# A change to a kernel

A Trainium2 kernel in raw Bass. Each change is traced through the code before it is run; then its result is given, and at the end why.

## The inputs

From the reference program:

~~~python
kernel_name = 'mk_adaln_d1_jaxref_r8_0735a8'
_drawn_inputs = setup_inputs
def setup_inputs(seed: int=0):
    np.random.seed(seed)
    _w = jnp.asarray
    def _L0_attn_setup():
        import jax, jax.numpy as jnp
        import numpy as np
        B, T, D = (4, 512, 128)
        def _ssm(v, A, C):
            decay = jax.nn.sigmoid(A)
            vT = jnp.swapaxes(v, 0, 1)
            def step(h, vt):
                h = decay * h + vt
                return (h, h)
            h0 = jnp.zeros(vT.shape[1:], dtype=v.dtype)
            _, hs = jax.lax.scan(step, h0, vT)
            return jnp.swapaxes(hs, 0, 1) * C
        key = jax.random.key(seed)
        ks = jax.random.split(key, 7)
        s_in = 1.0 / np.sqrt(D)
        return {'x': jax.random.normal(ks[0], (B, T, D), dtype=jnp.float32), 'W_in': jax.random.uniform(ks[1], (D, 2 * D), jnp.float32, -s_in, s_in), 'b_in': jax.random.uniform(ks[2], (2 * D,), jnp.float32, -s_in, s_in), 'A': jax.random.normal(ks[3], (D,), dtype=jnp.float32), 'C': jax.random.normal(ks[4], (D,), dtype=jnp.float32), 'W_out': jax.random.uniform(ks[5], (D, D), jnp.float32, -s_in, s_in), 'b_out': jax.random.uniform(ks[6], (D,), jnp.float32, -s_in, s_in)}
    _L0_attn_in = _L0_attn_setup()
    def _L0_ffn_setup():
        import jax, jax.numpy as jnp
        import numpy as np
        THRESHOLD = 0.1
        key = jax.random.key(seed)
        k1, k2, k3 = jax.random.split(key, 3)
        B, S, D, E = (4, 512, 128, 8)
        inputs = jax.random.normal(k1, (B, S, D), dtype=jnp.float32)
        gate_w = jax.random.normal(k2, (D, E), dtype=jnp.float32) * 0.02
        gate_b = jnp.zeros((E,), dtype=jnp.float32)
        expert_w = jax.random.normal(k3, (E, D, D), dtype=jnp.float32) * 0.02
        expert_b = jnp.zeros((E, D), dtype=jnp.float32)
        return {'inputs': inputs, 'gate_w': gate_w, 'gate_b': gate_b, 'expert_w': expert_w, 'expert_b': expert_b}
    _L0_ffn_in = _L0_ffn_setup()
    _L0_c = _w((lambda *s: np.random.randn(*s).astype(np.float32) * 0.05)(8, 128))
    _L0_wmod = _w((lambda *s: np.random.randn(*s).astype(np.float32) * 0.05)(128, 6 * 128) * 128 ** (-0.5))
    _d = {'L0_attn_x': _L0_attn_in['x'], 'L0_attn_W_in': _L0_attn_in['W_in'], 'L0_attn_b_in': _L0_attn_in['b_in'], 'L0_attn_A': _L0_attn_in['A'], 'L0_attn_C': _L0_attn_in['C'], 'L0_attn_W_out': _L0_attn_in['W_out'], 'L0_attn_b_out': _L0_attn_in['b_out'], 'L0_ffn_gate_w': _L0_ffn_in['gate_w'], 'L0_ffn_gate_b': _L0_ffn_in['gate_b'], 'L0_ffn_expert_w': _L0_ffn_in['expert_w'], 'L0_ffn_expert_b': _L0_ffn_in['expert_b'], 'L0_c': _L0_c, 'L0_wmod': _L0_wmod}
    _x0 = _d['L0_attn_x']
    _d['L0_attn_x'] = jax.random.normal(jax.random.fold_in(jax.random.key(seed), 1), (8, 1024, 128), dtype=_x0.dtype)
    del _x0
    return _d
def setup_inputs(seed=0):
    import zlib
    import numpy as np
    out = dict(_drawn_inputs(seed))
    spreads = {'L0_ffn_gate_b': (0.0, 0.8), 'L0_ffn_expert_b': (0.0, 0.777)}
    factors = {'L0_attn_b_in': 3.692, 'L0_attn_b_out': 4.289, 'L0_ffn_gate_w': 4.616}
    for name, (base, spread) in spreads.items():
        noise = np.random.default_rng([zlib.crc32(name.encode()), seed]).standard_normal(out[name].shape)
        drawn = base * np.exp(spread * noise) if base else spread * noise
        out[name] = jnp.asarray(drawn.astype(out[name].dtype))
    for name, factor in factors.items():
        out[name] = (out[name] * factor).astype(out[name].dtype)
    return out
~~~

## The kernel

This version passes the check below. Parts that the changes do not touch are left out, as marked.

~~~python
from contextlib import ExitStack
import concourse.bass as bass
from concourse import mybir
I32 = mybir.dt.int32
F32 = mybir.dt.float32
F32R = mybir.dt.float32r
BF16 = mybir.dt.bfloat16
ALU = mybir.AluOpType
ACT = mybir.ActivationFunctionType
AX = mybir.AxisListType
P = 128
TILES = 4
GROUP = TILES * P
LN_EPS = 1e-5
THRESHOLD = 0.1
GATE_FLOOR = 0.25
RSQRT_SEED = float(0x5F1FFFF9)
RSQRT_C, RSQRT_D = 0.703952253, 2.38924456
LAST_SCALE = 0.375
SLOTS = 4
RING = 4
HALVES = 8
DVE_HALF = 7
PART = 32
def adaln_kernel(nc, x_d, w_in_d, b_in_d, a_d, c_skip_d, w_out_d, b_out_d, gate_w_d, gate_b_d,
                 expert_w_d, expert_b_d, cond_d, wmod_d, out_d):
    batches, seq, d = x_d.shape
    experts = gate_w_d.shape[1]
# ... lines 29 to 31 left out
    TE = TILES * experts
    first_looped, looped = 1, groups - SLOTS
    x_g = x_d.rearrange("b t d -> (b t) d").rearrange("(g j p) d -> g p j d", j=TILES, p=P)
    out_g = out_d.rearrange("b t d -> (b t) d").rearrange("(g j p) d -> g p j d", j=TILES, p=P)
    with ExitStack() as ctx:
        def sb(name, shape, dt=F32):
            return ctx.enter_context(nc.sbuf_tensor(name, shape, dt))
        def bank(name):
            return ctx.enter_context(nc.psum_tensor(name, [P, 512], F32))
        def sem(name):
            return ctx.enter_context(nc.semaphore(name))
        ident = sb("ident", [P, P])
        w_in = sb("w_in", [P, 2 * P])
        wmod = sb("wmod", [P, 6 * P])
        w_out = sb("w_out", [P, P])
        w_outc = sb("w_outc", [P, P])
        w_outg = sb("w_outg", [P, batches, P])
        gate_w = sb("gate_w", [P, experts])
        gate_b = sb("gate_b", [1, TE])
        gate_b_rest = sb("gate_b_rest", [1, TE])
        gate_b_mid = sb("gate_b_mid", [1, TE])
        gate_b_parts = sb("gate_b_parts", [3 * PART, TE], BF16)
# ... lines 54 to 56 left out
        expert_b = sb("expert_b", [3 * TE, TILES * P])
        expert_b_parts = sb("expert_b_parts", [3 * TE, TILES * P], F32R)
        cond = sb("cond", [batches, P])
        cond_tanh = sb("cond_tanh", [batches, P])
# ... lines 61 to 63 left out
        a_col = sb("a_col", [P, 1])
        c_col = sb("c_col", [P, 1])
        c_half = sb("c_half", [P, 1])
        b_gate = sb("b_gate", [P, 1])
        b_gate_half = sb("b_gate_half", [P, 1])
        decay = sb("decay", [P, 1])
        a_tanh = sb("a_tanh", [P, 1])
        b_v_row = sb("b_v_row", [1, P])
        b_out_row = sb("b_out_row", [batches, P])
        res_row = sb("res_row", [1, P])
        res_rows = sb("res_rows", [batches, P])
        res_row_mid = sb("res_row_mid", [1, P])
        res_rows_mid = sb("res_rows_mid", [batches, P])
        b_v_parts = sb("b_v_parts", [3 * PART, P], BF16)
        ones_bf = sb("ones_bf", [3 * PART, GROUP], BF16)
        gab_parts = sb("gab_parts", [3 * PART, P], BF16)
        pick_bf = sb("pick_bf", [3 * PART, batches, P], BF16)
        pick = sb("pick", [batches, batches, P])
        g_abs = sb("g_abs", [batches, 2 * P])
        g_sign = sb("g_sign", [batches, 2 * P])
        g_rows = sb("g_rows", [batches, 2 * P])
        gb_all = sb("gb_all", [P, batches, P])
        x_in = sb("x_in", [P, SLOTS, GROUP])
# ... lines 87 to 119 left out
        ring = [bank(f"ring{r}") for r in range(RING)]
        bank_a = bank("bank_a")
        bank_b = bank("bank_b")
        bank_v = bank("bank_v")
        bank_g = bank("bank_g")
        cond_in = sem("cond_in")
        early_in = sem("early_in")
        late_in = sem("late_in")
        bias_in = sem("bias_in")
        zeroed = sem("zeroed")
        ident_zero = sem("ident_zero")
        ident_ready = sem("ident_ready")
        lo_ready = sem("lo_ready")
        tanh_ready = sem("tanh_ready")
        silu_ready = sem("silu_ready")
        hi_ready = sem("hi_ready")
        gb_ready = sem("gb_ready")
        picks_ready = sem("picks_ready")
        silu2_ready = sem("silu2_ready")
        mod_ready = sem("mod_ready")
        guarded = sem("guarded")
        v_bias_ready = sem("v_bias_ready")
        gate_b_ready = sem("gate_b_ready")
        outw_ready = sem("outw_ready")
        bias_parts_ready = sem("bias_parts_ready")
        prep_step = sem("prep_step")
        silu_t_done = sem("silu_t_done")
        mod_done = sem("mod_done")
        ga_done = sem("ga_done")
        gb_done = sem("gb_done")
        x_loaded = sem("x_loaded")
        x_ready = sem("x_ready")
        bn1_done = sem("bn1_done")
# ... lines 153 to 190 left out
        def steps(eng, step, first, last):
            for s in range(first, first_looped):
                step(s, 0)
            with eng.Fori(0, looped // SLOTS) as i:
                for s in range(first_looped, first_looped + SLOTS):
                    step(s, i)
            for s in range(first_looped + looped, last + 1):
                step(s, 0)
        def wait_apart(eng, *waits):
            waits = [(semaphore, v if isinstance(v, int) else eng.to_reg(v)) for semaphore, v in waits]
            eng.wait_ge(ident_ready, 1)
            for semaphore, value in waits:
                eng.wait_ge(semaphore, value)
        def tile(buf, slot, j):
            return buf[:, slot, j * P:(j + 1) * P]
        def by_tile(ap):
            return ap.rearrange("p (j n) -> p j n", j=TILES)
        def slot_of(buf, g):
            if isinstance(g, int):
                return by_tile(buf[:, g % SLOTS, :])
            return buf[:, bass.ds(g % SLOTS, 1), :].rearrange("p s (j n) -> p (s j) n", j=TILES)
        @block.sync
        def _(sp):
            def arrived(g):
                sp.wait_ge(x_loaded, 16 * (g + 1))
                sp.sem_inc(x_ready, 1)
            def load(g):
                sp.dma_start(slot_of(x_in, g), x_g[g]).then_inc(x_loaded, 16)
            def refill(g):
                wait_apart(sp, (x1_ready, g + 1))
                sp.dma_start(slot_of(x_in, g), x_g[g + SLOTS]).then_inc(x_loaded, 16)
                arrived(g + SLOTS)
            def store(g):
                wait_apart(sp, (out_ready, g + 1))
                sp.dma_start(out_g[g], slot_of(x1, g)).then_inc(out_sent, 16)
                sp.wait_ge(out_sent, 16 * (g + 1))
                sp.sem_inc(x1_free, 1)
            load(0)
            sp.sem_inc(x1_free, SLOTS)
            sp.sem_inc(mix_ready, 1)
            sp.dma_start(cond[:, :], cond_d).then_inc(cond_in, 16)
            sp.dma_start(wmod[:, :], wmod_d).then_inc(cond_in, 16)
            sp.dma_start(w_in[:, :], w_in_d).then_inc(early_in, 16)
            for g in range(1, SLOTS):
                arrived(g - 1)
                load(g)
            arrived(SLOTS - 1)
            head = 3
            for g in range(head):
                refill(g)
            with sp.Fori(0, groups - SLOTS - head) as g:
                store(g)
                refill(g + head)
            sp.sem_inc(x_ready, 2)
            with sp.Fori(groups - SLOTS - head, groups) as g:
                store(g)
            sp.wait_ge(out_sent, 16 * groups)
        @block.gpsimd
        def _(pool):
            nc.gpsimd.memset(ident[:, :], 0.0).then_inc(ident_zero, 1)
            nc.gpsimd.memset(expert_b[:, :], 0.0).then_inc(zeroed, 1)
            pool.wait_ge(ident_zero, 1)
            nc.gpsimd.affine_select(out=ident[:, :], in_=ident[:, :], compare_op=ALU.not_equal,
                                    fill=1.0, base=0, pattern=[[-1, P]],
                                    channel_multiplier=1).then_inc(ident_ready, 1)
            nc.gpsimd.memset(b_v_parts[:, :], 0.0)
            nc.gpsimd.memset(gab_parts[:, :], 0.0)
            nc.gpsimd.memset(gate_b_parts[:, :], 0.0)
            nc.gpsimd.memset(ones_bf[:, :], 1.0)
            nc.gpsimd.memset(pick_bf[:, :, :], 0.0).then_inc(zeroed, 1)
            def norm(src, slot_src, dst, pair, col):
                for j in range(TILES):
                    last = nc.gpsimd.tensor_scalar(
                        tile(dst, pair % 2, j), tile(src, slot_src, j),
                        neg_mean[:, pair % 2, col + j:col + j + 1],
                        rstd[:, pair % 2, col + j:col + j + 1], ALU.add, ALU.mult)
                return last
            def fold(g, t, q):
                for k in (2 * t, 2 * t + 1):
                    pool.wait_ge(e_used[k % RING], 2 * g + k // RING + 1 + 2 * q)
                nc.gpsimd.tensor_tensor(z[:, g % 2, t, 0:4, :], z[:, g % 2, t, 0:4, :],
                                        z[:, g % 2, t, 4:8, :], ALU.add).then_inc(pair_added, 1)
            def step(s, i):
                q = SLOTS * i
                g1, g0, gt = s + 1, s, s - 1
                E, T = 0 <= g0 < groups, 0 <= gt < groups
# ... lines 277 to 292 left out
                if T:
# ... lines 294 to 297 left out
                    nc.gpsimd.tensor_tensor(
                        mix_g[:, gt % 2], mix[:, gt % 2],
                        gb_all[:, bass.ds(b, 1), :].to_broadcast([P, TILES, P]),
                        ALU.mult).then_inc(mixg_ready, 1)
                if E:
                    pool.wait_ge(pair_added, 4 * g0 + 2 + 4 * q)
                    nc.gpsimd.tensor_tensor(z[:, g0 % 2, 0:2, 0:2, :], z[:, g0 % 2, 0:2, 0:2, :],
                                            z[:, g0 % 2, 0:2, 2:4, :], ALU.add).then_inc(pair_added, 1)
                if s == -3:
                    pool.wait_ge(hi_ready, 1)
                    nc.gpsimd.tensor_tensor(expert_w_lo[:, :], expert_w[:, :],
                                            expert_w_hi[:, :].bitcast(F32),
                                            ALU.subtract).then_inc(lo_ready, 1)
            steps(pool, step, -3, groups)
        @block.scalar
        def _(act):
            def column(v):
                return v.rearrange("(p o) -> p o", o=1)
            def row(v):
                return v.rearrange("(o n) -> o n", o=1)
            act.dma_start(a_col[:, :], column(a_d)).then_inc(early_in, 16)
            act.dma_start(b_gate[:, :], column(b_in_d[P:2 * P])).then_inc(early_in, 16)
            act.dma_start(c_col[:, :], column(c_skip_d)).then_inc(early_in, 16)
            act.dma_start(b_v_row[:, :], row(b_in_d[0:P])).then_inc(early_in, 16)
            act.dma_start(b_out_row[:, :], row(b_out_d).to_broadcast([batches, P])).then_inc(early_in, 16)
            act.dma_start(w_out[:, :], w_out_d).then_inc(late_in, 16)
            act.dma_start(gate_w[:, :], gate_w_d).then_inc(late_in, 16)
            act.dma_start(gate_b[:, :].rearrange("o (j e) -> o j e", j=TILES),
                          row(gate_b_d).unsqueeze(1).to_broadcast([1, TILES, experts])).then_inc(late_in, 16)
            for h in range(2):
                act.dma_start(
                    expert_w[:, h * 512:(h + 1) * 512].rearrange("p (e n) -> p e n", e=4),
                    expert_w_d[4 * h:4 * h + 4].rearrange("e d n -> d e n")).then_inc(late_in, 16)
            act.wait_ge(cond_in, 32)
            act.wait_ge(early_in, 16 * 6)
            nc.scalar.activation(cond_tanh[:, :], cond[:, :], ACT.Tanh, scale=0.5)
            nc.scalar.activation(a_tanh[:, :], a_col[:, :], ACT.Tanh, scale=0.5)
            nc.scalar.mul(b_gate_half[:, :], b_gate[:, :], 0.5)
            nc.scalar.mul(c_half[:, :], c_col[:, :], 0.5).then_inc(tanh_ready, 1)
            act.wait_ge(silu_t_done, 1)
            nc.scalar.mul(silu_t[:, :], bank_a[:, 0:batches], 0.5).then_inc(silu_ready, 1)
            act.wait_ge(zeroed, 1)
            for part in range(3):
                for t in range(TILES):
                    r = part * TE + t * experts
                    act.dma_start(expert_b[r:r + experts, t * P:(t + 1) * P], expert_b_d).then_inc(bias_in, 16)
            def late_prep():
                act.wait_ge(late_in, 16 * 5)
                nc.scalar.copy(expert_w_hi[:, :], expert_w[:, :]).then_inc(hi_ready, 1)
                act.wait_ge(bias_in, 16 * 3 * TILES)
                nc.scalar.copy(expert_b_parts[:, :], expert_b[:, :]).then_inc(hi_ready, 1)
                act.wait_ge(gb_done, 1)
                for h in range(2):
                    last = nc.scalar.copy(gb_all[:, 4 * h:4 * h + 4, :],
                                          ring[2 + h][:, :].rearrange("p (b n) -> p b n", b=4))
                last.then_inc(gb_ready, 1)
            def mod(k, b):
                return mod_cols[:, k, bass.ds(b, 1)]
            def weigh(g0, k, q):
                r, t, h = k % RING, k // 2, k % 2
                act.wait_ge(e_ready[r], 2 * g0 + k // RING + 1 + 2 * q)
                for e in range(4 * h, 4 * h + 4):
                    last = nc.scalar.activation(
                        z[:, g0 % 2, t, e, :], ring[r][:, (e % 4) * P:(e % 4 + 1) * P], ACT.Copy,
                        scale=wts[:, g0 % 2, t, e:e + 1])
                last.then_inc(e_used[r], 1)
            def step(s, i):
# ... lines 365 to 367 left out
                A, B, E, T = 0 <= g2 < groups, 0 <= g1 < groups, 0 <= g0 < groups, 0 <= gt < groups
# ... lines 369 to 418 left out
        def _(dve):
            vec = nc.vector
            made = [0]
            def prep(ins):
                made[0] += 1
                ins.then_inc(prep_step, 1)
                dve.wait_ge(prep_step, made[0])
            def split_rows(src, rest, mid, dst, n):
                prep(vec.tensor_copy(dst[0:n, :], src))
                prep(vec.tensor_tensor(rest, src, dst[0:n, :], ALU.subtract))
                prep(vec.tensor_copy(dst[PART:PART + n, :], rest))
                prep(vec.tensor_copy(mid, dst[PART:PART + n, :]))
                prep(vec.tensor_tensor(rest, rest, mid, ALU.subtract))
                return vec.tensor_copy(dst[2 * PART:2 * PART + n, :], rest)
            def picks():
                one_hot = ident[0:batches, 0:batches].unsqueeze(2).to_broadcast([batches, batches, P])
                dve.wait_ge(ident_ready, 1)
                vec.tensor_copy(pick[:, :, :], one_hot)
                dve.wait_ge(zeroed, 2)
                for part in range(3):
                    last = vec.tensor_copy(pick_bf[PART * part:PART * part + batches, :, :], one_hot)
                last.then_inc(picks_ready, 1)
            def modulation():
                dve.wait_ge(mod_done, 1)
                for k, plus in ((0, 0.0), (1, 1.0), (2, 0.0), (3, 1.0)):
                    last = vec.tensor_scalar(mod_cols[:, k, :], bank_b[:, k * batches:(k + 1) * batches],
                                             plus, None, ALU.add)
                last.then_inc(mod_ready, 1)
                dve.wait_ge(mod_done, 2)
                rows = bank_v[0:batches, 0:2 * P]
                prep(vec.tensor_scalar(g_sign[:, :], rows, 0.0, 2.0, ALU.is_ge, ALU.mult))
                prep(vec.tensor_scalar(g_sign[:, :], g_sign[:, :], -1.0, None, ALU.add))
                prep(vec.tensor_tensor(g_abs[:, :], g_sign[:, :], rows, ALU.mult))
                vec.scalar_tensor_tensor(out=g_rows[:, :], in0=g_abs[:, :], scalar=GATE_FLOOR,
                                         in1=g_sign[:, :], op0=ALU.max, op1=ALU.mult).then_inc(guarded, 1)
            def v_bias():
                prep(vec.tensor_scalar(decay[:, :], a_tanh[:, :], 0.5, 0.5, ALU.mult, ALU.add))
                split_rows(b_v_row[:, :], res_row[:, :], res_row_mid[:, :], b_v_parts, 1) \
                    .then_inc(v_bias_ready, 1)
            def out_weights():
                dve.wait_ge(late_in, 16 * 5)
                split_rows(gate_b[:, :], gate_b_rest[:, :], gate_b_mid[:, :], gate_b_parts, 1) \
                    .then_inc(gate_b_ready, 1)
                prep(vec.tensor_scalar(w_outc[:, :], w_out[:, :], c_half[:, 0:1], None, ALU.mult))
                dve.wait_ge(ga_done, 1)
                for h in range(2):
                    vec.tensor_tensor(w_outg[:, 4 * h:4 * h + 4, :],
                                      ring[h][:, :].rearrange("p (b n) -> p b n", b=4),
                                      w_outc[:, :].unsqueeze(1).to_broadcast([P, 4, P]), ALU.mult)
                prep(vec.tensor_tensor(res_rows[:, :], g_rows[:, 0:P], b_out_row[:, :], ALU.mult))
                split_rows(res_rows[:, :], res_rows[:, :], res_rows_mid[:, :], gab_parts, batches) \
                    .then_inc(outw_ready, 1)
            def bias_parts():
                dve.wait_ge(hi_ready, 2)
                low = slice(2 * TE, 3 * TE)
                vec.tensor_tensor(expert_b_parts[low, :], expert_b[low, :],
                                  expert_b_parts[low, :].bitcast(F32), ALU.subtract) \
                    .then_inc(bias_parts_ready, 1)
            def stats(buf, g, bn, j):
                return vec.bn_stats(bn[:, j, :], tile(buf, g % SLOTS, j))
            ROOT = 9
# ... lines 480 to 515 left out
            ROUTER, ROUTER_ALL = 6, 10
            def router(n, g, q):
                def before(k):
                    dve.wait_ge(router_step, ROUTER * g + k + ROUTER * q)
# ... lines 520 to 565 left out
            def weigh_last(n, g, q):
                if n == 0:
                    dve.wait_ge(e_ready[3], 2 * g + 2 + 2 * q)
                    dve.wait_ge(e_used[2], 2 * g + 2 + 2 * q)
                ins = vec.scalar_tensor_tensor(
                    out=z[:, g % 2, 3, n, :], in0=ring[3][:, n * P:(n + 1) * P],
                    scalar=wts[:, g % 2, 3, 4 + n:5 + n], in1=z[:, g % 2, 3, n, :],
                    op0=ALU.mult, op1=ALU.add)
                if n == 3:
                    ins.then_inc(e_used[3], 1)
            def step(s, i):
                q = SLOTS * i
                g2, g1, g0, gt = s + 2, s + 1, s, s - 1
                A, B, E, T = 0 <= g2 < groups, 0 <= g1 < groups, 0 <= g0 < groups, 0 <= gt < groups
                next_norm = 0 <= g2 + 2 < groups
                more_x = 0 <= g2 + 3 < groups
                def x_stats(j):
                    if more_x:
                        if j == 0:
                            dve.wait_ge(x_ready, g2 + 4 + q)
                        ins = stats(x_in, g2 + 3, bn1, j)
                        if j == TILES - 1:
                            ins.then_inc(bn1_done, 1)
                if A:
                    dve.wait_ge(gate_done, g2 + 1 + q)
                    dve.wait_ge(scan_done, g2 + 1 + q)
                    vec.scalar_tensor_tensor(out=y_t[:, g2 % 2, :], in0=gate_th[:, g2 % 2, :], scalar=1.0,
                                             in1=hs[:, g2 % 2, :], op0=ALU.add,
                                             op1=ALU.mult).then_inc(y_ready, 1)
                if T:
                    dve.wait_ge(pair_added, 4 * gt + 3 + 4 * q)
# ... lines 597 to 600 left out
                    vec.tensor_reduce(mix[:, gt % 2, 2:4, :],
                                      z[:, gt % 2, 2:4, 0:4, :].rearrange("p t e n -> p t n e"),
                                      AX.X, ALU.add).then_inc(mix_step, 1)
                if g2 == 0:
                    out_weights()
                if g1 == 0:
                    bias_parts()
                if A:
                    dve.wait_ge(o_ready, g2 + 1 + q)
                    dve.wait_ge(x1_free, g2 + 1 + q)
                    vec.tensor_tensor(x1[:, g2 % SLOTS, :], bank_a[:, :], x_in[:, g2 % SLOTS, :],
                                      ALU.add).then_inc(x1_ready, 1)
                    dve.wait_ge(x1_ready, g2 + 1 + q)
                    for j in range(TILES):
# ... lines 615 to 627 left out
                for n in range(ROOT + 1):
# ... lines 629 to 639 left out
                    if n == 4 and B:
                        dve.wait_ge(h2_ready, g1 + 1 + q)
                        vec.tensor_tensor(h2_lo[:, g1 % 2, :], h2_t[:, g1 % 2, :],
                                          h2_hi[:, g1 % 2, :].bitcast(F32),
                                          ALU.subtract).then_inc(h2_split, 1)
                    if n == 5:
                        x_stats(2)
# ... lines 647 to 649 left out
                        x_stats(3)
                if 0 <= g2 + 1 < groups:
                    if g2 + 1 == 0:
                        v_bias()
                    dve.wait_ge(v_ready, g2 + 2 + q)
                    if (g2 + 1) % per_batch:
                        dve.wait_ge(scan_done, g2 + 1 + q)
                    vec.tensor_tensor_scan(
                        hs[:, (g2 + 1) % 2, :], decay[:, 0:1].to_broadcast([P, GROUP]), bank_v[:, :],
                        hs[:, g2 % 2, GROUP - 1:GROUP] if (g2 + 1) % per_batch else 0.0,
                        ALU.mult, ALU.add).then_inc(scan_done, 1)
                for n in range(2, ROUTER_ALL):
                    if B:
# ... lines 663 to 665 left out
                    if n == 3 and T:
                        dve.wait_ge(mixg_ready, gt + 1 + q)
                        vec.tensor_tensor(x1[:, gt % SLOTS, :],
                                          mix_g[:, gt % 2].rearrange("p j n -> p (j n)"),
                                          x1[:, gt % SLOTS, :], ALU.add).then_inc(out_ready, 1)
            vec.memset(mean_var[:, :, :], 1.0)
            picks()
            dve.wait_ge(tanh_ready, 1)
            vec.scalar_tensor_tensor(out=cond_silu2[:, :], in0=cond_tanh[:, :], scalar=1.0,
                                     in1=cond[:, :], op0=ALU.add, op1=ALU.mult).then_inc(silu2_ready, 1)
            step(-5, 0)
            step(-4, 0)
# ... lines 678 to 680 left out
        def _(pe):
# ... lines 682 to 684 left out
            nc.tensor.transpose(bank_a[:, 0:batches], cond_silu2[:, :],
                                ident[0:batches, 0:batches]).then_inc(silu_t_done, 1)
            pe.wait_ge(silu_ready, 1)
            pe.wait_ge(cond_in, 32)
            for k, section in enumerate((0, 1, 3, 4)):
                last = mm(bank_b[:, k * batches:(k + 1) * batches],
                          wmod[:, section * P:(section + 1) * P], silu_t[:, :], start=True, stop=True)
            last.then_inc(mod_done, 1)
            for k, section in enumerate((2, 5)):
                last = mm(bank_v[0:batches, k * P:(k + 1) * P], silu_t[:, :],
                          wmod[:, section * P:(section + 1) * P], start=True, stop=True)
            last.then_inc(mod_done, 1)
            def gate_rows():
                pe.wait_ge(picks_ready, 1)
                pe.wait_ge(guarded, 1)
                for k, done in ((0, ga_done), (1, gb_done)):
                    for b in range(batches):
                        last = mm(ring[2 * k + b // 4][:, (b % 4) * P:(b % 4 + 1) * P], pick[:, b, :],
                                  g_rows[:, k * P:(k + 1) * P], start=True, stop=True)
                    last.then_inc(done, 1)
            def turn(bank_x, src, par, done):
                for j in range(TILES):
                    last = nc.tensor.transpose(bank_x[:, j * P:(j + 1) * P], tile(src, par, j), ident[:, :])
                last.then_inc(done, 1)
            def half(k, g0, q):
                r, t, h = k % RING, k // 2, k % 2
                if g0 >= 1 or k >= RING:
                    pe.wait_ge(e_used[r], 2 * g0 + k // RING + 2 * q)
                cols = slice(4 * h * P, (4 * h + 4) * P)
                hi, lo = tile(h2_hi, g0 % 2, t), tile(h2_lo, g0 % 2, t)
                mm(ring[r][:, :], hi, expert_w_hi[:, cols], start=True, stop=False)
                mm(ring[r][:, :], hi, expert_w_lo[:, cols], start=False, stop=False)
                mm(ring[r][:, :], lo, expert_w_hi[:, cols], start=False, stop=True).then_inc(e_ready[r], 1)
            def step(s, i):
# ... lines 719 to 721 left out
                A, B, E, T = 0 <= g2 < groups, 0 <= g1 < groups, 0 <= g0 < groups, 0 <= gt < groups
                if s == -2:
                    gate_rows()
                if s == 0:
                    pe.wait_ge(lo_ready, 1)
                    pe.wait_ge(outw_ready, 1)
                    pe.wait_ge(gb_ready, 1)
                if A:
                    pe.wait_ge(h1_ready, g2 + 1 + q)
                    if g2 == 0:
                        pe.wait_ge(early_in, 16 * 6)
                        pe.wait_ge(v_bias_ready, 1)
                    if g0 >= 1:
                        pe.wait_ge(mix_ready, g0 + q)
                    mm(bank_v[:, :], b_v_parts[:, :], ones_bf[:, :], start=True, stop=False)
                    mm(bank_v[:, :], w_in[:, 0:P], h1_t[:, g2 % 2, :], start=False,
                       stop=True).then_inc(v_ready, 1)
                    if g0 >= 1:
                        pe.wait_ge(wt_copied, g0 + q)
# ... lines 741 to 752 left out
                if T:
# ... lines 754 to 760 left out
                    mm(bank_v[:, :], w_parts_t[:, gt % 2, :], expert_b_parts[:, :], start=True,
                       stop=True).then_inc(bias_ready, 1)
                if A:
                    pe.wait_ge(y_ready, g2 + 1 + q)
                    if g2 == 0:
                        pe.wait_ge(outw_ready, 1)
                    b = g2 // per_batch + bq
                    mm(bank_a[:, :], pick_bf[:, bass.ds(b, 1), :].rearrange("p b n -> p (b n)"),
                       gab_parts[:, :].unsqueeze(1).to_broadcast([3 * PART, TILES, P]),
                       start=True, stop=False)
                    for j in range(TILES):
                        last = mm(bank_a[:, j * P:(j + 1) * P], tile(y_t, g2 % 2, j),
                                  w_outg[:, bass.ds(b, 1), :].rearrange("p b n -> p (b n)"),
                                  start=False, stop=(j == TILES - 1))
                    last.then_inc(o_ready, 1)
                if E:
                    half(3, g0, q)
                if B:
                    pe.wait_ge(h2_ready, g1 + 1 + q)
                    if g1 == 0:
                        pe.wait_ge(gate_b_ready, 1)
                    mm(bank_b[:, 0:TE], ones_bf[:, 0:P], gate_b_parts[:, :], start=True, stop=False)
                    for j in range(TILES):
                        last = mm(bank_b[:, j * experts:(j + 1) * experts], tile(h2_t, g1 % 2, j),
                                  gate_w[:, :], start=False, stop=(j == TILES - 1))
                    last.then_inc(logit_ready, 1)
                if E:
                    half(4, g0, q)
# ... lines 789 to 803 left out
_INS = ["L0_attn_x", "L0_attn_W_in", "L0_attn_b_in", "L0_attn_A", "L0_attn_C", "L0_attn_W_out",
        "L0_attn_b_out", "L0_ffn_gate_w", "L0_ffn_gate_b", "L0_ffn_expert_w", "L0_ffn_expert_b",
        "L0_c", "L0_wmod"]
_OUTS = [((8, 1024, 128), "float32")]
def kernel(**inputs):
# ... lines 809 to 814 left out
    for name in _INS:
        a = _np.ascontiguousarray(inputs[name])
        arrays[f"in_{name}_dram"] = a
        args.append(nc.dram_tensor(f"in_{name}_dram", a.shape, _mybir.dt.from_np(a.dtype), kind="ExternalInput").ap())
    for i, (shape, dtype) in enumerate(_OUTS):
        dt = _mybir.dt.from_np(_np.dtype(dtype))
        args.append(nc.dram_tensor(f"out_{i}_dram", shape, dt, kind="ExternalOutput").ap())
# ... lines 822 to 825 left out
~~~

## The check

Each version is built for the chip and then run in the instruction-level simulator with its race detector on. The run must end, and the outputs must be finite and agree with the reference within bounds. A version can fail by a data race, a semaphore race, a deadlock, NaN or inf, wrong values, a read of memory that it has not written, or a refusal by the build. The simulator fills memory that was never written with NaN and refuses most reads of bytes that still belong to an earlier tile. The race detector takes semaphore waits and drains, with what follows from them, as order. Queue order serves between TensorE's matmuls and transposes, except in the row-tile case below; on another engine it does not order a compute instruction's write after an earlier compute instruction's read, whatever the distance. It also counts as data races, when nothing orders them, two engines on one PSUM bank and 32-partition quadrant, reads included; two matmuls from different row tiles of one tiling mode into one bank and quadrant; and two Pool instructions in which different Q7 cores both read or both write the same 16 partitions, the cores being counted from each operand's start partition. A wait on an engine's compute instruction covers its earlier compute instructions. Most reads of SBUF or PSUM bytes last written under another tensor's name are refused, padding included.

## Change 1, to the kernel above

~~~diff
--- before.py
+++ after.py
@@ -69,16 +69,18 @@
         decay = sb("decay", [P, 1])
         a_tanh = sb("a_tanh", [P, 1])
         b_v_row = sb("b_v_row", [1, P])
+        b_v_rest = sb("b_v_rest", [1, P])
+        b_v_mid = sb("b_v_mid", [1, P])
         b_out_row = sb("b_out_row", [batches, P])
-        res_row = sb("res_row", [1, P])
-        res_rows = sb("res_rows", [batches, P])
-        res_row_mid = sb("res_row_mid", [1, P])
-        res_rows_mid = sb("res_rows_mid", [batches, P])
+        gab_rest = sb("gab_rest", [batches, P])
+        gab_mid = sb("gab_mid", [batches, P])
+        g_rest = sb("g_rest", [batches, 2 * P])
+        g_mid = sb("g_mid", [batches, 2 * P])
         b_v_parts = sb("b_v_parts", [3 * PART, P], BF16)
         ones_bf = sb("ones_bf", [3 * PART, GROUP], BF16)
         gab_parts = sb("gab_parts", [3 * PART, P], BF16)
         pick_bf = sb("pick_bf", [3 * PART, batches, P], BF16)
-        pick = sb("pick", [batches, batches, P])
+        g_parts = sb("g_parts", [3 * PART, 2 * P], BF16)
         g_abs = sb("g_abs", [batches, 2 * P])
         g_sign = sb("g_sign", [batches, 2 * P])
         g_rows = sb("g_rows", [batches, 2 * P])
@@ -123,30 +125,34 @@
         bank_v = bank("bank_v")
         bank_g = bank("bank_g")
         cond_in = sem("cond_in")
-        early_in = sem("early_in")
+        wmod_in = sem("wmod_in")
+        w_in_in = sem("w_in_in")
+        vectors_in = sem("vectors_in")
+        w_out_in = sem("w_out_in")
         late_in = sem("late_in")
         bias_in = sem("bias_in")
         zeroed = sem("zeroed")
-        ident_zero = sem("ident_zero")
         ident_ready = sem("ident_ready")
         lo_ready = sem("lo_ready")
         tanh_ready = sem("tanh_ready")
         silu_ready = sem("silu_ready")
         hi_ready = sem("hi_ready")
         gb_ready = sem("gb_ready")
-        picks_ready = sem("picks_ready")
+        gate_parts_ready = sem("gate_parts_ready")
         silu2_ready = sem("silu2_ready")
         mod_ready = sem("mod_ready")
         guarded = sem("guarded")
         v_bias_ready = sem("v_bias_ready")
         gate_b_ready = sem("gate_b_ready")
+        gab_ready = sem("gab_ready")
         outw_ready = sem("outw_ready")
         bias_parts_ready = sem("bias_parts_ready")
         prep_step = sem("prep_step")
+        pool_prep_step = sem("pool_prep_step")
         silu_t_done = sem("silu_t_done")
         mod_done = sem("mod_done")
-        ga_done = sem("ga_done")
-        gb_done = sem("gb_done")
+        gates_done = sem("gates_done")
+        x_first = [sem(f"x_first{g}") for g in range(SLOTS)]
         x_loaded = sem("x_loaded")
         x_ready = sem("x_ready")
         bn1_done = sem("bn1_done")
@@ -201,6 +207,13 @@
             eng.wait_ge(ident_ready, 1)
             for semaphore, value in waits:
                 eng.wait_ge(semaphore, value)
+        def split_rows(ops, prep, src, rest, mid, dst, n):
+            prep(ops.tensor_copy(dst[0:n, :], src))
+            prep(ops.tensor_tensor(rest, src, dst[0:n, :], ALU.subtract))
+            prep(ops.tensor_copy(dst[PART:PART + n, :], rest))
+            prep(ops.tensor_copy(mid, dst[PART:PART + n, :]))
+            prep(ops.tensor_tensor(rest, rest, mid, ALU.subtract))
+            return ops.tensor_copy(dst[2 * PART:2 * PART + n, :], rest)
         def tile(buf, slot, j):
             return buf[:, slot, j * P:(j + 1) * P]
         def by_tile(ap):
@@ -212,10 +225,8 @@
         @block.sync
         def _(sp):
             def arrived(g):
-                sp.wait_ge(x_loaded, 16 * (g + 1))
+                sp.wait_ge(x_loaded, 16 * (g + 1 - SLOTS))
                 sp.sem_inc(x_ready, 1)
-            def load(g):
-                sp.dma_start(slot_of(x_in, g), x_g[g]).then_inc(x_loaded, 16)
             def refill(g):
                 wait_apart(sp, (x1_ready, g + 1))
                 sp.dma_start(slot_of(x_in, g), x_g[g + SLOTS]).then_inc(x_loaded, 16)
@@ -225,16 +236,21 @@
                 sp.dma_start(out_g[g], slot_of(x1, g)).then_inc(out_sent, 16)
                 sp.wait_ge(out_sent, 16 * (g + 1))
                 sp.sem_inc(x1_free, 1)
-            load(0)
+            def first_load(g):
+                sp.dma_start(slot_of(x_in, g), x_g[g]).then_inc(x_first[g], 16)
+            sp.dma_start(cond[:, :], cond_d).then_inc(cond_in, 16)
+            first_load(0)
+            sp.dma_start(wmod[:, :], wmod_d).then_inc(wmod_in, 16)
+            first_load(1)
+            sp.dma_start(w_in[:, :], w_in_d).then_inc(w_in_in, 16)
+            sp.dma_start(w_out[:, :], w_out_d).then_inc(w_out_in, 16)
+            first_load(2)
+            first_load(3)
             sp.sem_inc(x1_free, SLOTS)
             sp.sem_inc(mix_ready, 1)
-            sp.dma_start(cond[:, :], cond_d).then_inc(cond_in, 16)
-            sp.dma_start(wmod[:, :], wmod_d).then_inc(cond_in, 16)
-            sp.dma_start(w_in[:, :], w_in_d).then_inc(early_in, 16)
-            for g in range(1, SLOTS):
-                arrived(g - 1)
-                load(g)
-            arrived(SLOTS - 1)
+            for g in range(SLOTS):
+                sp.wait_ge(x_first[g], 16)
+                sp.sem_inc(x_ready, 1)
             head = 3
             for g in range(head):
                 refill(g)
@@ -247,17 +263,33 @@
             sp.wait_ge(out_sent, 16 * groups)
         @block.gpsimd
         def _(pool):
-            nc.gpsimd.memset(ident[:, :], 0.0).then_inc(ident_zero, 1)
-            nc.gpsimd.memset(expert_b[:, :], 0.0).then_inc(zeroed, 1)
-            pool.wait_ge(ident_zero, 1)
+            made = [0]
+            def prep(ins):
+                made[0] += 1
+                ins.then_inc(pool_prep_step, 1)
+                pool.wait_ge(pool_prep_step, made[0])
+            prep(nc.gpsimd.memset(ident[:, :], 0.0))
             nc.gpsimd.affine_select(out=ident[:, :], in_=ident[:, :], compare_op=ALU.not_equal,
                                     fill=1.0, base=0, pattern=[[-1, P]],
                                     channel_multiplier=1).then_inc(ident_ready, 1)
-            nc.gpsimd.memset(b_v_parts[:, :], 0.0)
-            nc.gpsimd.memset(gab_parts[:, :], 0.0)
-            nc.gpsimd.memset(gate_b_parts[:, :], 0.0)
-            nc.gpsimd.memset(ones_bf[:, :], 1.0)
             nc.gpsimd.memset(pick_bf[:, :, :], 0.0).then_inc(zeroed, 1)
+            nc.gpsimd.memset(expert_b[:, :], 0.0).then_inc(zeroed, 1)
+            for rows in (b_v_parts, gate_b_parts, g_parts, gab_parts):
+                nc.gpsimd.memset(rows[:, :], 0.0)
+            nc.gpsimd.memset(ones_bf[:, :], 1.0).then_inc(zeroed, 1)
+            pool.wait_ge(zeroed, 3)
+            pool.wait_ge(vectors_in, 16 * 6)
+            split_rows(nc.gpsimd, prep, b_v_row[:, :], b_v_rest[:, :], b_v_mid[:, :], b_v_parts, 1) \
+                .then_inc(v_bias_ready, 1)
+            split_rows(nc.gpsimd, prep, gate_b[:, :], gate_b_rest[:, :], gate_b_mid[:, :], gate_b_parts,
+                       1).then_inc(gate_b_ready, 1)
+            pool.wait_ge(gate_b_ready, 1)
+            def gab():
+                pool.wait_ge(guarded, 1)
+                prep(nc.gpsimd.tensor_tensor(gab_rest[:, :], g_rows[:, 0:P], b_out_row[:, :], ALU.mult))
+                split_rows(nc.gpsimd, prep, gab_rest[:, :], gab_rest[:, :], gab_mid[:, :], gab_parts,
+                           batches).then_inc(gab_ready, 1)
+                pool.wait_ge(gab_ready, 1)
             def norm(src, slot_src, dst, pair, col):
                 for j in range(TILES):
                     last = nc.gpsimd.tensor_scalar(
@@ -304,6 +336,7 @@
                     nc.gpsimd.tensor_tensor(z[:, g0 % 2, 0:2, 0:2, :], z[:, g0 % 2, 0:2, 0:2, :],
                                             z[:, g0 % 2, 0:2, 2:4, :], ALU.add).then_inc(pair_added, 1)
                 if s == -3:
+                    gab()
                     pool.wait_ge(hi_ready, 1)
                     nc.gpsimd.tensor_tensor(expert_w_lo[:, :], expert_w[:, :],
                                             expert_w_hi[:, :].bitcast(F32),
@@ -315,41 +348,41 @@
                 return v.rearrange("(p o) -> p o", o=1)
             def row(v):
                 return v.rearrange("(o n) -> o n", o=1)
-            act.dma_start(a_col[:, :], column(a_d)).then_inc(early_in, 16)
-            act.dma_start(b_gate[:, :], column(b_in_d[P:2 * P])).then_inc(early_in, 16)
-            act.dma_start(c_col[:, :], column(c_skip_d)).then_inc(early_in, 16)
-            act.dma_start(b_v_row[:, :], row(b_in_d[0:P])).then_inc(early_in, 16)
-            act.dma_start(b_out_row[:, :], row(b_out_d).to_broadcast([batches, P])).then_inc(early_in, 16)
-            act.dma_start(w_out[:, :], w_out_d).then_inc(late_in, 16)
+            act.dma_start(a_col[:, :], column(a_d)).then_inc(vectors_in, 16)
+            act.dma_start(b_gate[:, :], column(b_in_d[P:2 * P])).then_inc(vectors_in, 16)
+            act.dma_start(c_col[:, :], column(c_skip_d)).then_inc(vectors_in, 16)
+            act.dma_start(b_v_row[:, :], row(b_in_d[0:P])).then_inc(vectors_in, 16)
+            act.dma_start(b_out_row[:, :], row(b_out_d).to_broadcast([batches, P])).then_inc(vectors_in, 16)
+            act.dma_start(gate_b[:, :].rearrange("o (j e) -> o j e", j=TILES),
+                          row(gate_b_d).unsqueeze(1).to_broadcast([1, TILES, experts])).then_inc(vectors_in, 16)
+            act.wait_ge(cond_in, 16)
+            nc.scalar.activation(cond_tanh[:, :], cond[:, :], ACT.Tanh, scale=0.5).then_inc(tanh_ready, 1)
             act.dma_start(gate_w[:, :], gate_w_d).then_inc(late_in, 16)
-            act.dma_start(gate_b[:, :].rearrange("o (j e) -> o j e", j=TILES),
-                          row(gate_b_d).unsqueeze(1).to_broadcast([1, TILES, experts])).then_inc(late_in, 16)
             for h in range(2):
                 act.dma_start(
                     expert_w[:, h * 512:(h + 1) * 512].rearrange("p (e n) -> p e n", e=4),
                     expert_w_d[4 * h:4 * h + 4].rearrange("e d n -> d e n")).then_inc(late_in, 16)
-            act.wait_ge(cond_in, 32)
-            act.wait_ge(early_in, 16 * 6)
-            nc.scalar.activation(cond_tanh[:, :], cond[:, :], ACT.Tanh, scale=0.5)
+            act.wait_ge(vectors_in, 16 * 6)
             nc.scalar.activation(a_tanh[:, :], a_col[:, :], ACT.Tanh, scale=0.5)
             nc.scalar.mul(b_gate_half[:, :], b_gate[:, :], 0.5)
             nc.scalar.mul(c_half[:, :], c_col[:, :], 0.5).then_inc(tanh_ready, 1)
             act.wait_ge(silu_t_done, 1)
             nc.scalar.mul(silu_t[:, :], bank_a[:, 0:batches], 0.5).then_inc(silu_ready, 1)
-            act.wait_ge(zeroed, 1)
+            act.wait_ge(zeroed, 2)
             for part in range(3):
                 for t in range(TILES):
                     r = part * TE + t * experts
                     act.dma_start(expert_b[r:r + experts, t * P:(t + 1) * P], expert_b_d).then_inc(bias_in, 16)
             def late_prep():
-                act.wait_ge(late_in, 16 * 5)
+                act.wait_ge(late_in, 16 * 3)
                 nc.scalar.copy(expert_w_hi[:, :], expert_w[:, :]).then_inc(hi_ready, 1)
                 act.wait_ge(bias_in, 16 * 3 * TILES)
                 nc.scalar.copy(expert_b_parts[:, :], expert_b[:, :]).then_inc(hi_ready, 1)
-                act.wait_ge(gb_done, 1)
-                for h in range(2):
-                    last = nc.scalar.copy(gb_all[:, 4 * h:4 * h + 4, :],
-                                          ring[2 + h][:, :].rearrange("p (b n) -> p b n", b=4))
+                act.wait_ge(gates_done, 1)
+                for h in range(RING):
+                    last = nc.scalar.copy(
+                        gb_all[:, 2 * h:2 * h + 2, :],
+                        ring[h][:, :].rearrange("p (b k n) -> p b k n", b=2, k=2)[:, :, 1, :])
                 last.then_inc(gb_ready, 1)
             def mod(k, b):
                 return mod_cols[:, k, bass.ds(b, 1)]
@@ -423,21 +456,12 @@
                 made[0] += 1
                 ins.then_inc(prep_step, 1)
                 dve.wait_ge(prep_step, made[0])
-            def split_rows(src, rest, mid, dst, n):
-                prep(vec.tensor_copy(dst[0:n, :], src))
-                prep(vec.tensor_tensor(rest, src, dst[0:n, :], ALU.subtract))
-                prep(vec.tensor_copy(dst[PART:PART + n, :], rest))
-                prep(vec.tensor_copy(mid, dst[PART:PART + n, :]))
-                prep(vec.tensor_tensor(rest, rest, mid, ALU.subtract))
-                return vec.tensor_copy(dst[2 * PART:2 * PART + n, :], rest)
             def picks():
                 one_hot = ident[0:batches, 0:batches].unsqueeze(2).to_broadcast([batches, batches, P])
                 dve.wait_ge(ident_ready, 1)
-                vec.tensor_copy(pick[:, :, :], one_hot)
-                dve.wait_ge(zeroed, 2)
+                dve.wait_ge(zeroed, 1)
                 for part in range(3):
-                    last = vec.tensor_copy(pick_bf[PART * part:PART * part + batches, :, :], one_hot)
-                last.then_inc(picks_ready, 1)
+                    vec.tensor_copy(pick_bf[PART * part:PART * part + batches, :, :], one_hot)
             def modulation():
                 dve.wait_ge(mod_done, 1)
                 for k, plus in ((0, 0.0), (1, 1.0), (2, 0.0), (3, 1.0)):
@@ -451,23 +475,22 @@
                 prep(vec.tensor_tensor(g_abs[:, :], g_sign[:, :], rows, ALU.mult))
                 vec.scalar_tensor_tensor(out=g_rows[:, :], in0=g_abs[:, :], scalar=GATE_FLOOR,
                                          in1=g_sign[:, :], op0=ALU.max, op1=ALU.mult).then_inc(guarded, 1)
-            def v_bias():
-                prep(vec.tensor_scalar(decay[:, :], a_tanh[:, :], 0.5, 0.5, ALU.mult, ALU.add))
-                split_rows(b_v_row[:, :], res_row[:, :], res_row_mid[:, :], b_v_parts, 1) \
-                    .then_inc(v_bias_ready, 1)
+                dve.wait_ge(guarded, 1)
+                dve.wait_ge(zeroed, 3)
+                split_rows(vec, prep, g_rows[:, :], g_rest[:, :], g_mid[:, :], g_parts, batches) \
+                    .then_inc(gate_parts_ready, 1)
             def out_weights():
-                dve.wait_ge(late_in, 16 * 5)
-                split_rows(gate_b[:, :], gate_b_rest[:, :], gate_b_mid[:, :], gate_b_parts, 1) \
-                    .then_inc(gate_b_ready, 1)
+                dve.wait_ge(w_out_in, 16)
+                dve.wait_ge(tanh_ready, 2)
+                vec.tensor_scalar(decay[:, :], a_tanh[:, :], 0.5, 0.5, ALU.mult, ALU.add)
                 prep(vec.tensor_scalar(w_outc[:, :], w_out[:, :], c_half[:, 0:1], None, ALU.mult))
-                dve.wait_ge(ga_done, 1)
-                for h in range(2):
-                    vec.tensor_tensor(w_outg[:, 4 * h:4 * h + 4, :],
-                                      ring[h][:, :].rearrange("p (b n) -> p b n", b=4),
-                                      w_outc[:, :].unsqueeze(1).to_broadcast([P, 4, P]), ALU.mult)
-                prep(vec.tensor_tensor(res_rows[:, :], g_rows[:, 0:P], b_out_row[:, :], ALU.mult))
-                split_rows(res_rows[:, :], res_rows[:, :], res_rows_mid[:, :], gab_parts, batches) \
-                    .then_inc(outw_ready, 1)
+                dve.wait_ge(gates_done, 1)
+                for h in range(RING):
+                    last = vec.tensor_tensor(
+                        w_outg[:, 2 * h:2 * h + 2, :],
+                        ring[h][:, :].rearrange("p (b k n) -> p b k n", b=2, k=2)[:, :, 0, :],
+                        w_outc[:, :].unsqueeze(1).to_broadcast([P, 2, P]), ALU.mult)
+                last.then_inc(outw_ready, 1)
             def bias_parts():
                 dve.wait_ge(hi_ready, 2)
                 low = slice(2 * TE, 3 * TE)
@@ -601,8 +624,6 @@
                     vec.tensor_reduce(mix[:, gt % 2, 2:4, :],
                                       z[:, gt % 2, 2:4, 0:4, :].rearrange("p t e n -> p t n e"),
                                       AX.X, ALU.add).then_inc(mix_step, 1)
-                if g2 == 0:
-                    out_weights()
                 if g1 == 0:
                     bias_parts()
                 if A:
@@ -650,7 +671,7 @@
                         x_stats(3)
                 if 0 <= g2 + 1 < groups:
                     if g2 + 1 == 0:
-                        v_bias()
+                        out_weights()
                     dve.wait_ge(v_ready, g2 + 2 + q)
                     if (g2 + 1) % per_batch:
                         dve.wait_ge(scan_done, g2 + 1 + q)
@@ -670,6 +691,7 @@
                                           x1[:, gt % SLOTS, :], ALU.add).then_inc(out_ready, 1)
             vec.memset(mean_var[:, :, :], 1.0)
             picks()
+            dve.wait_ge(cond_in, 16)
             dve.wait_ge(tanh_ready, 1)
             vec.scalar_tensor_tensor(out=cond_silu2[:, :], in0=cond_tanh[:, :], scalar=1.0,
                                      in1=cond[:, :], op0=ALU.add, op1=ALU.mult).then_inc(silu2_ready, 1)
@@ -685,7 +707,7 @@
             nc.tensor.transpose(bank_a[:, 0:batches], cond_silu2[:, :],
                                 ident[0:batches, 0:batches]).then_inc(silu_t_done, 1)
             pe.wait_ge(silu_ready, 1)
-            pe.wait_ge(cond_in, 32)
+            pe.wait_ge(wmod_in, 16)
             for k, section in enumerate((0, 1, 3, 4)):
                 last = mm(bank_b[:, k * batches:(k + 1) * batches],
                           wmod[:, section * P:(section + 1) * P], silu_t[:, :], start=True, stop=True)
@@ -695,13 +717,11 @@
                           wmod[:, section * P:(section + 1) * P], start=True, stop=True)
             last.then_inc(mod_done, 1)
             def gate_rows():
-                pe.wait_ge(picks_ready, 1)
-                pe.wait_ge(guarded, 1)
-                for k, done in ((0, ga_done), (1, gb_done)):
-                    for b in range(batches):
-                        last = mm(ring[2 * k + b // 4][:, (b % 4) * P:(b % 4 + 1) * P], pick[:, b, :],
-                                  g_rows[:, k * P:(k + 1) * P], start=True, stop=True)
-                    last.then_inc(done, 1)
+                pe.wait_ge(gate_parts_ready, 1)
+                for b in range(batches):
+                    last = mm(ring[b // 2][:, (b % 2) * 2 * P:(b % 2 + 1) * 2 * P], pick_bf[:, b, :],
+                              g_parts[:, :], start=True, stop=True)
+                last.then_inc(gates_done, 1)
             def turn(bank_x, src, par, done):
                 for j in range(TILES):
                     last = nc.tensor.transpose(bank_x[:, j * P:(j + 1) * P], tile(src, par, j), ident[:, :])
@@ -724,12 +744,11 @@
                     gate_rows()
                 if s == 0:
                     pe.wait_ge(lo_ready, 1)
-                    pe.wait_ge(outw_ready, 1)
                     pe.wait_ge(gb_ready, 1)
                 if A:
                     pe.wait_ge(h1_ready, g2 + 1 + q)
                     if g2 == 0:
-                        pe.wait_ge(early_in, 16 * 6)
+                        pe.wait_ge(w_in_in, 16)
                         pe.wait_ge(v_bias_ready, 1)
                     if g0 >= 1:
                         pe.wait_ge(mix_ready, g0 + q)
@@ -763,6 +782,7 @@
                 if A:
                     pe.wait_ge(y_ready, g2 + 1 + q)
                     if g2 == 0:
+                        pe.wait_ge(gab_ready, 1)
                         pe.wait_ge(outw_ready, 1)
                     b = g2 // per_batch + bq
                     mm(bank_a[:, :], pick_bf[:, bass.ds(b, 1), :].rearrange("p b n -> p (b n)"),
@@ -779,6 +799,7 @@
                     pe.wait_ge(h2_ready, g1 + 1 + q)
                     if g1 == 0:
                         pe.wait_ge(gate_b_ready, 1)
+                        pe.wait_ge(late_in, 16 * 3)
                     mm(bank_b[:, 0:TE], ones_bf[:, 0:P], gate_b_parts[:, :], start=True, stop=False)
                     for j in range(TILES):
                         last = mm(bank_b[:, j * experts:(j + 1) * experts], tile(h2_t, g1 % 2, j),
~~~

### Trace

1. Hunks in order.
 - Buffers: `res_*` become `b_v_rest`, `b_v_mid`, `gab_rest`, `gab_mid`. `pick` goes. `g_rest`, `g_mid`, `g_parts` [96, 256] bf16 come.
 - Semaphores: `early_in` is split into `wmod_in`, `w_in_in`, `vectors_in`, `w_out_in`. `ga_done` and `gb_done` become `gates_done`. `gate_parts_ready`, `gab_ready`, `pool_prep_step` and `x_first[0..3]` are new.
 - `split_rows` is shared between engines.
 - SP: load order, one semaphore per first load, `arrived` counted from SLOTS.
 - Pool: `prep`, reordered memsets, splits of `b_v_row` and `gate_b`, `gab()` at s == -3.
 - ACT: DMA order, `tanh_ready` twice, `zeroed` 2, `late_in` 48, `gb_all` copied out of `ring[0..3]`.
 - DVE: gate split in `modulation`; `out_weights` reads `ring[0..3]` and moves to where `v_bias` was.
 - PE: `gate_rows` uses `pick_bf` and `g_parts`, two batches per ring bank, and several waits change.

2. SBUF space. `pick` frees 8*128*4 = 4096 bytes per partition. The new tensors add 1024 + 1024 + 512 bytes, and the renamed ones cancel. The total falls.

3. SP counts. `x_first[g]` gets 16 from one DMA and is waited at 16, then `x_ready` rises to 4. `refill(0)` loads group 4 and calls `arrived(4)`, which waits 16*(4+1-4) = 16. `refill(1)` waits 32, and `refill(g)` in general waits 16*(g+1). Each refill waits before the next is issued, so no later DMA can fill an earlier count. This closes.

4. DMA sums. `vectors_in`: a, b_gate, c, b_v, b_out, gate_b make six, 96, and every wait is for 96. `late_in`: gate_w plus two expert halves make 48, waited in `late_prep` and now on PE before the router matmul at `g1 == 0`. `w_out` is waited by DVE as `w_out_in` 16, `wmod` by PE, `w_in` by PE at g2 == 0. `cond` is waited by ACT and DVE at 16. All full counts.

5. Does a Pool split write partitions that another Q7 core writes? `dst[PART:PART+n, :]` starts at partition 32, and its core is counted from the operand's start, so core 0 writes there, while the memset of the same rows used core 2. `pool.wait_ge(zeroed, 3)` comes after the `ones_bf` memset and covers all earlier memsets. Inside the split each instruction except the last is waited by `prep`; after the first split's last copy comes another instruction on core 0, and after the second stands `pool.wait_ge(gate_b_ready, 1)`. In `gab`, the first `prep` wait covers earlier Pool work and only then does core 0 write partition 32; `gab_ready` closes the end. The stale-read warning of the Trainium skill's "GPSIMD Engine Reference" is thus met.

6. Identity and `zeroed`. `prep` orders the memset of `ident` before `affine_select`. The increments are `pick_bf` = 1, `expert_b` = 2, `ones_bf` = 3, on one engine in order. DVE `picks` waits 1, the ACT bias DMAs wait 2, and the DVE gate split waits 3 before writing `g_parts`. These match.

7. `tanh_ready`: value 1 is `cond_tanh`, value 2 is `c_half` and the earlier `a_tanh`. DVE waits 1 before `cond_silu2` and 2 before `decay`. The `prep` on `w_outc` covers `decay` ahead of the scan.

8. `gate_rows`: for b = 0 it writes `ring[0]` columns 0..255, for b = 1 columns 256..511, for b = 7 `ring[3]` columns 256..511. Each output is 256 fp32, inside one 2 KiB bank. The one-hot rows 32p+b meet part p of batch b, and the remaining rows are zero in both operands. Three bf16 parts carry the fp32 value. A later `start=True` clears bits, not data, so the earlier half survives. `pick_bf` is ordered by `gate_parts_ready`, a later DVE instruction.

9. Does moving `out_weights` deadlock? DVE at s = -3 waits `gates_done`, given by PE at the start of its s = -2. The very next DVE wait there is `v_ready` 1, which PE also gives in s = -2, so PE can already reach that step. `gate_rows` needs `gate_parts_ready`, made in `modulation`; its call is left out. Its `mod_ready` presumably feeds the first h1, which must precede `v_ready` 1, so an earlier place is likely. No cycle shows in the printed lines.

10. Removed waits on PE. `guarded` before bank_v is overwritten is replaced by `gate_parts_ready`, which is later on DVE. `outw_ready` at s == 0 is still waited at g2 == 0, before `half` first writes `ring`. `gb_ready` remains for the ACT reads.

11. Who reads the ring banks after `gates_done`? Before, DVE waited `ga_done` and read `ring[h]` for h in 0, 1, while ACT waited `gb_done` and read `ring[2 + h]`: separate banks. Now ACT runs `act.wait_ge(gates_done, 1)` and `for h in range(RING):` copies `ring[h][:, :]...[:, :, 1, :]`. DVE runs `dve.wait_ge(gates_done, 1)` and `for h in range(RING):` multiplies `ring[h][:, :]...[:, :, 0, :]`. Both touch banks 0, 1, 2, 3 on all 128 partitions. The columns differ (0..127 and 256..383 for DVE, 128..255 and 384..511 for ACT), but the Trainium skill's "PSUM — Partial Sum Buffer" says two engines on one bank and quadrant collide, reads against reads and disjoint columns included.

12. Is there an order between them? DVE first needs ACT to wait on `outw_ready` or something later on DVE; `late_prep` waits only `late_in`, `bias_in` and `gates_done`. ACT first needs DVE to wait `gb_ready` or something later on ACT; `out_weights` waits `w_out_in`, `tanh_ready`, its own `prep_step` and `gates_done`, and nothing stands between the last wait and the reads. `gb_ready` is waited in print only by PE at s == 0, too late; a Pool use may lie in left-out lines and would order neither pair.

13. Could the call place of `late_prep`, left out, give an indirect order? Pool waits `hi_ready` 1 at the end of its step -3, so `late_prep` begins before Pool's later steps can feed ACT. An order would need ACT to have waited earlier on something DVE does after `out_weights`, such as the scan of group 0. No printed line does so. The reverse order is excluded, since the ACT copies themselves follow `gates_done` and DVE waits on no product of them.

14. Weighing. Counts, Pool cores, space and gate arithmetic hold. The one finding is the pair of unordered PSUM readers on `ring[0..3]`, both released by the same increment, so the collision is met in the prologue before any output. A left-out order through the call place of `late_prep` is the remaining doubt. The forecast is a data race on a PSUM bank between ACT's `gb_all` copies and DVE's `w_outg` products.

Verdict before the run: it fails with a data race (chance of passing: 9 in 100).

### Result

The version failed with a data race.

~~~text
PsumBankConflict: PSUM bank conflict (core 0): DVE READ(ring0) and the earlier Activation READ(ring0) both use PSUM bank 0, partitions 0-31, and nothing orders them: the earlier instruction is Activation instruction #30 and engine DVE is only synchronized with Activation instructions through #14.
Prior Instruction I-544 : ACT TensorCopy wait:S[gates_done]>=1 out=[dt.float32@gb_all_set:[[1024, 128], [1, 256]]] in=[dt.float32@ring0_set+128:[[512, 128], [256, 2], [1, 128]]] 
Current Instruction I-1163 : DVE TensorTensor wait:S[gates_done]>=1 out=[dt.float32@w_outg_set:[[1024, 128], [1, 256]]] in=[dt.float32@ring0_set:[[512, 128], [256, 2], [1, 128]], dt.float32@w_outc_set:[[128, 128], [0, 2], [1, 128]]] op=AluOpType.mult 
~~~

## Trying a fix

Step 11 found this fault: the DVE read of `ring0` (I-1163) and Activation's #30 (I-544) share bank 0, both released by `gates_done`; DVE is synchronized only through #14. The repair needs DVE to wait `gb_ready`, which covers all four banks.

~~~diff
--- before.py
+++ after.py
@@ -486,4 +486,5 @@
                 prep(vec.tensor_scalar(w_outc[:, :], w_out[:, :], c_half[:, 0:1], None, ALU.mult))
                 dve.wait_ge(gates_done, 1)
+                dve.wait_ge(gb_ready, 1)
                 for h in range(RING):
                     last = vec.tensor_tensor(
~~~

`gb_ready` rises with ACT's last `gb_all` copy, so all four ACT reads precede DVE's. The risk is a deadlock if ACT needed a DVE result after `out_weights`; but the message has ACT's `ring0` copy running before DVE's read, and no wait stands between the copies. PE still holds its ring writes until both engines have read. The remaining doubt is a second fault that the collision hid, in the new Pool splits or later steps. Chance of passing: 86 in 100.

The patched version passed the check.

The run confirms that `gb_ready` orders the two readers without a deadlock; the patched version was not run on a chip. The patch cures the fault: all of ACT's reads of the four banks now come before DVE's. DVE now also sits behind `late_in` 48 and `bias_in`, which `late_prep` waits first. The call place of `late_prep` is not printed, so it is the run, and not the printed lines alone, that shows that the new wait closes no cycle. "The repair needs DVE to wait `gb_ready`" is too strong: ACT waiting `outw_ready` before its copies would order the pair too, likely without a cycle.

## Why change 1 failed

The deciding rule is in the check's text and in the Trainium skill's PSUM page: a conflict is counted per bank and 32-partition quadrant, reads included, so disjoint columns do not help. Before the change separate banks protected these lines. A chip would be harmed when the reads overlap: the page measured ScalarE reads against VectorE reads raising `PSUM_COLLISION` with mostly wrong data. Whether this kernel's timing overlaps them was not run.

The trace in hindsight. Step 11 decided it, with step 12 showing that no printed wait orders the two readers. Step 1 is wrong in one detail that does not touch the verdict: `early_in` was split only into `w_in_in` and `vectors_in`, while `wmod_in` takes its load from `cond_in` and `w_out_in` from `late_in`. Step 8 says that the remaining rows are zero in both operands; for one batch, the rows of the other batches are zero only in `pick_bf`, not in `g_parts`, which is enough for the product. Step 9 guessed where `modulation` is called, and step 13 rested on the left-out call place of `late_prep`; the message settles step 13's doubt, since it says that nothing orders the two reads. The patched version differs by one wait, and its pass supports steps 3 to 7 on counts and Pool cores, and step 9 on the absence of a deadlock.

To carry over. When a change brings two engines onto one PSUM bank and 32-partition quadrant, for reads or writes, check that waits or drains, directly or through another engine, order the two accesses. One shared producer semaphore and disjoint columns do not separate them.
